# A change to a kernel

A Trainium2 kernel in Tile. Each change is traced through the code before it is run; then its result is given, and at the end why.

## The inputs

The reference program's inputs, by name, type and shape:

~~~text
L0_attn_a_x: float32 [1, 2048, 128]
L0_attn_a_w_attn: float32 [384, 128]
L0_attn_a_b_attn: float32 [384]
L0_attn_a_w_proj: float32 [128, 128]
L0_attn_a_b_proj: float32 [128]
L0_attn_b_q_w: float32 [128, 128]
L0_attn_b_q_b: float32 [128]
L0_attn_b_k_w: float32 [128, 128]
L0_attn_b_k_b: float32 [128]
L0_attn_b_v_w: float32 [128, 128]
L0_attn_b_v_b: float32 [128]
L0_attn_b_o_w: float32 [128, 128]
L0_attn_b_o_b: float32 [128]
L0_attn_b_qn_scale: float32 [128]
L0_attn_b_kn_scale: float32 [128]
L0_ffn_router_w: float32 [16, 128]
L0_ffn_correction_bias: float32 [16]
L0_ffn_gate_w: float32 [16, 128, 32]
L0_ffn_up_w: float32 [16, 128, 32]
L0_ffn_down_w: float32 [16, 32, 128]
L0_ffn_shared_gate_w: float32 [256, 128]
L0_ffn_shared_up_w: float32 [256, 128]
L0_ffn_shared_down_w: float32 [128, 256]
L1_attn_a_qkv: float32 [128, 3, 16, 64]
L1_attn_a_out_w: float32 [16, 64, 128]
L1_attn_a_rpe_bias: float32 [16, 256]
L1_attn_b_Wq: float32 [128, 128]
L1_attn_b_bq: float32 [128]
L1_attn_b_Wk: float32 [128, 128]
L1_attn_b_bk: float32 [128]
L1_attn_b_Wv: float32 [128, 128]
L1_attn_b_bv: float32 [128]
L1_attn_b_Wo: float32 [128, 128]
L1_attn_b_bo: float32 [128]
L1_ffn_Wg: float32 [128, 8]
L1_ffn_W1: float32 [8, 128, 512]
L1_ffn_b1: float32 [8, 512]
L1_ffn_W2: float32 [8, 512, 128]
L1_ffn_b2: float32 [8, 128]
~~~

## The kernel

This version passes the check below. Parts that the changes do not touch are left out, as marked.

~~~python
from contextlib import ExitStack
import numpy as np
import concourse.bass as bass
import concourse.tile as tile
from concourse import mybir
from concourse.masks import make_identity
from concourse._compat import with_exitstack
F32 = mybir.dt.float32
BF16 = mybir.dt.bfloat16
I32 = mybir.dt.int32
AF = mybir.ActivationFunctionType
ALU = mybir.AluOpType
AX = mybir.AxisListType
PSUM = bass.MemoryType.PSUM
DRAM = bass.MemoryType.DRAM
P = 128
T = 2048
NT = T // P
C = 128
NB = T // 512
NH = 16
HD = 8
# ... lines 23 to 28 stand in the diff
WF = {"g": (0, 512), "u": (512, 1024), "sg": (1024, 1280), "su": (1280, 1536), "d": (1536, 2048), "sd": (2048, 2304), "r": (2304, 2320)}
WL = {"q": (0, 128), "k": (128, 256), "v": (256, 384), "o": (384, 512)}
PB_NAMES = ("a_q", "a_k", "b_q", "b_qs", "b_k", "b_ks", "b_qn", "b_kn", "l_q", "l_k", "l_v")
PB = {n: (i, i + 1) for i, n in enumerate(PB_NAMES)} | {"b1": (11, 43)}
RV = {"a_v": (0, 128), "a_o": (128, 256), "b_v": (256, 384), "b_o": (384, 512), "l_o": (512, 640), "corr": (640, 656)}
@with_exitstack
def tile_kernel(ctx, tc, x_in, w_a, w_b, w_f, w_l, pb_in, rv_in, rope, qkv, out_w, rpe_t, wg, w1, w2, b2, out, n_stages=8):
    nc = tc.nc
    const = ctx.enter_context(tc.tile_pool(name="const", bufs=1))
    ident = const.tile([P, P], F32, name="ident")
    make_identity(nc, ident)
    ones = const.tile([P, P], F32, name="ones")
    nc.gpsimd.memset(ones, 1.0)
    upper = const.tile([P, P], F32, name="upper")
    nc.gpsimd.affine_select(out=upper, in_=ones, compare_op=ALU.is_gt, fill=0.0, base=0, pattern=[[1, P]], channel_multiplier=-1)
    eps = const.tile([P, 1], F32, name="eps")
    nc.gpsimd.memset(eps, 1e-5)
    eps8 = const.tile([P, 1], F32, name="eps8")
    nc.gpsimd.memset(eps8, 1e-8)
    hmask = const.tile([P, NH], F32, name="hmask")
    nc.gpsimd.affine_select(out=hmask, in_=ones[:, :NH], compare_op=ALU.is_ge, fill=0.0, base=0, pattern=[[-HD, NH]], channel_multiplier=1)
    nc.gpsimd.affine_select(out=hmask, in_=hmask, compare_op=ALU.is_ge, fill=0.0, base=HD - 1, pattern=[[HD, NH]], channel_multiplier=-1)
    x = const.tile([P, NT, C], F32, name="x")
    for i in range(4):
        nc.sync.dma_start(x[:, 4 * i : 4 * i + 4, :], x_in[512 * i : 512 * i + 512, :].rearrange("(t p) c -> p t c", p=P))
    pb = const.tile([P, 43], F32, name="pb")
    nc.sync.dma_start(pb, pb_in)
    rv = const.tile([P, 656], F32, name="rv")
    nc.sync.dma_start(rv, rv_in.partition_broadcast(P))
    first = ctx.enter_context(ExitStack())
    w0 = first.enter_context(tc.tile_pool(name="w0", bufs=1))
# ... lines 60 to 63 left out
    wb = w0.tile([P, 768], F32, name="wb")
    nc.sync.dma_start(wb, w_b)
# ... lines 66 to 69 left out
    b2s = const.tile([8, C], F32, name="b2s")
    nc.sync.dma_start(b2s, b2)
    def col(t, table, name, a=0, b=None):
        lo, hi = table[name]
        return t[:, lo + a : (hi if b is None else lo + b)]
    turn = [0]
    def evacuate(dst, src):
        turn[0] += 1
        if turn[0] % 2:
            nc.vector.tensor_copy(dst, src)
        else:
            nc.scalar.copy(dst, src)
    def layernorm(pool, xln):
        stats = pool.tile([P, NT, 6], F32, name="ln_stats")
        mv = pool.tile([P, NT, 2], F32, name="ln_mv")
        for t in range(NT):
            nc.vector.bn_stats(stats[:, t, :], x[:, t, :])
            nc.vector.bn_aggr(mv[:, t, :], stats[:, t, :])
        sd = pool.tile([P, NT], F32, name="ln_sd")
        nc.scalar.activation(sd, mv[:, :, 1], AF.Sqrt, bias=eps)
        rs = pool.tile([P, NT], F32, name="ln_rs")
# ... lines 91 to 100 stand in the diff
                v = d[:, 512 * i : 512 * i + 512]
                flat = ps.rearrange("p a b -> p (a b)")
                if scale is None:
                    evacuate(v, flat)
                else:
                    nc.vector.tensor_scalar(v, flat, scale[n], None, ALU.mult)
    def normed_xT(pool, tmp, psum, tag):
        xT = pool.tile([P, T], F32, name="xT")
        xln = tmp.tile([P, NT, C], F32, name="xln")
        layernorm(tmp, xln)
        transposed(psum, xln, xT, tag)
        return xT
    def attention_a():
        with ExitStack() as st:
            pool = st.enter_context(tc.tile_pool(name="a_pool", bufs=1))
            dbl = st.enter_context(tc.tile_pool(name="a_dbl", bufs=2))
            small = st.enter_context(tc.tile_pool(name="a_small", bufs=4))
            p_sc = st.enter_context(tc.tile_pool(name="a_psc", bufs=2, space=PSUM))
            p_tp = st.enter_context(tc.tile_pool(name="a_ptp", bufs=2, space=PSUM))
            p_po = st.enter_context(tc.tile_pool(name="a_ppo", bufs=1, space=PSUM))
            p_mi = st.enter_context(tc.tile_pool(name="a_pmi", bufs=1, space=PSUM))
            kT = pool.tile([P, T], F32, name="a_kT")
            v = pool.tile([P, NT, C], F32, name="a_v")
            ssum = pool.tile([P, T], F32, name="a_ssum")
# ... lines 125 to 131 left out
            rows_i = pool.tile([P, 1], I32, name="a_rows_i")
# ... lines 133 to 139 left out
            nc.vector.tensor_scalar_mul(bk, col(pb, PB, "a_k"), S3)
            po = p_po.tile([P, 4, P], F32, name="a_po")
            nc.vector.memset(po, 0.0)
            with tc.tile_pool(name="a_tmp", bufs=1) as tmp:
                xT = normed_xT(pool, tmp, p_tp, "tp")
            probs = st.enter_context(tc.tile_pool(name="a_probs", bufs=6))
            for i in range(NB):
                ps = p_sc.tile([P, 1024], F32, name="k_ps", tag="sc")
                nc.tensor.matmul(ps[:, :512], lhsT=col(wa, WA, "k"), rhs=xT[:, 512 * i : 512 * i + 512], start=True, stop=True)
                nc.scalar.activation(kT[:, 512 * i : 512 * i + 512], ps[:, :512], AF.Identity, bias=bk, scale=S3)
            for i in range(NB):
                ps = p_tp.tile([P, 4, P], F32, name="v_ps", tag="tp")
                for u in range(4):
                    t = 4 * i + u
                    nc.tensor.matmul(ps[:, u, :], lhsT=xT[:, t * P : (t + 1) * P], rhs=col(wa, WA, "v"), start=True, stop=True)
                nc.vector.tensor_add(v[:, 4 * i : 4 * i + 4, :], ps, col(rv, RV, "a_v").unsqueeze(1).to_broadcast([P, 4, C]))
            ready = {}
            def prepare(t):
                q0, w = t * P, (t + 1) * P
                ps = p_mi.tile([P, P], F32, name="q_ps", tag="mi")
                nc.tensor.matmul(ps, lhsT=col(wa, WA, "q"), rhs=xT[:, q0:w], start=True, stop=True)
                qT = dbl.tile([P, P], F32, name="a_qT")
                nc.vector.tensor_scalar(qT, ps, col(pb, PB, "a_q"), None, ALU.add)
                qm = dbl.tile([P, NH, P], F32, name="a_qm")
                full = [P, NH, P]
                nc.gpsimd.tensor_mul(qm, qT.unsqueeze(1).to_broadcast(full), hmask.unsqueeze(2).to_broadcast(full))
                yield
                s0 = pool.tile([P, T], F32, name="a_s0")
                for c0 in range(0, w, 512):
                    c1 = min(c0 + 512, w)
                    ps = p_mi.tile([P, 512], F32, name="s0_ps", tag="mi")
                    nc.tensor.matmul(ps[:, : c1 - c0], lhsT=qm[:, 0, :], rhs=kT[:, c0:c1], start=True, stop=True)
                    if c0 < q0:
                        e = min(c1, q0)
                        nc.scalar.activation(s0[:, c0:e], ps[:, : e - c0], AF.Relu)
                    if c1 == w:
                        nc.vector.scalar_tensor_tensor(s0[:, q0:w], ps[:, q0 - c0 : w - c0], 0.0, lower, ALU.max, ALU.mult)
                    yield
                nc.vector.memset(s0[:, 0:1], 0.0)
                ff = dbl.tile([P, T], F32, name="a_ff")
                for c0 in range(0, w, 512):
                    c1 = min(c0 + 512, w)
                    ps = p_mi.tile([P, 512], F32, name="ff_ps", tag="mi")
                    nc.tensor.matmul(ps[:, : c1 - c0], lhsT=upper, rhs=s0[:, c0:c1], start=True, stop=(t == 0))
                    if t:
                        nc.tensor.matmul(ps[:, : c1 - c0], lhsT=ones, rhs=ssum[:, c0:c1], start=False, stop=True)
                    if c0 < q0:
                        e = min(c1, q0)
                        nc.scalar.copy(ff[:, c0:e], ps[:, : e - c0])
                    if c1 == w:
                        nc.vector.tensor_add(ff[:, q0:w], ps[:, q0 - c0 : w - c0], bigu)
# ... lines 191 to 194 left out
                if w > 3 * P:
                    keep = n_first if t == 3 else n_later
                    thr = small.tile([P, 1], I32, name="a_thr")
                    nc.vector.memset(thr, 0)
                    thr_f = thr.bitcast(F32)
                    junk = pool.tile([P, T], BF16, name="a_junk")
                    for bit in range(30, -1, -1):
                        cand = small.tile([P, 1], I32, name="a_cand")
                        nc.vector.tensor_scalar(cand, thr, 1 << bit, None, ALU.bitwise_or)
                        cnt = small.tile([P, 1], F32, name="a_cnt")
                        nc.vector.tensor_scalar(junk[:, :w], ffw, cand.bitcast(F32), None, ALU.is_lt, ALU.add, accum_out=cnt)
                        ok = small.tile([P, 1], I32, name="a_ok")
# ... lines 207 to 210 left out
                    nc.vector.tensor_scalar(junk[:, :w], ffw, thr_f, None, ALU.is_lt, ALU.add, accum_out=cnt)
                    room = small.tile([P, 1], F32, name="a_room")
                    nc.vector.tensor_sub(room, keep, cnt)
                    eq = pool.tile([P, T], F32, name="a_eq")
                    nc.vector.tensor_scalar(eq[:, :w], ffw, thr_f, None, ALU.is_equal)
                    yield
                    nth = pool.tile([P, T], F32, name="a_nth")
                    nc.vector.tensor_tensor_scan(nth[:, :w], eq[:, :w], eq[:, :w], 0.0, ALU.add, ALU.max)
                    yield
                    nc.vector.scalar_tensor_tensor(eq[:, :w], nth[:, :w], room, eq[:, :w], ALU.is_gt, ALU.mult)
                    yield
                    nc.vector.scalar_tensor_tensor(eq[:, :w], ffw, thr_f, eq[:, :w], ALU.is_gt, ALU.add)
                    yield
                    nc.vector.scalar_tensor_tensor(ffw, eq[:, :w], BIG, ffw, ALU.mult, ALU.add)
                    nc.vector.tensor_mul(ff[:, q0:w], ff[:, q0:w], offdiag)
                ready[t] = (qm, ff)
            def weigh(t, h, den):
                w = (t + 1) * P
                qm, ff = ready[t]
                s = dbl.tile([P, T], F32, name="a_s")
                mx = small.tile([P, 2], F32, name="a_mx")
                chunks = range(0, w, 1024)
                for n, c0 in enumerate(chunks):
                    c1 = min(c0 + 1024, w)
                    sc = p_sc.tile([P, 1024], F32, name="a_sc", tag="sc")
                    for b0 in range(c0, c1, 512):
                        b1 = min(b0 + 512, c1)
                        nc.tensor.matmul(sc[:, b0 - c0 : b1 - c0], lhsT=qm[:, h, :], rhs=kT[:, b0:b1], start=True, stop=True)
                    nc.vector.tensor_tensor_reduce(
                        out=s[:, c0:c1], in0=sc[:, : c1 - c0], in1=ff[:, c0:c1], scale=1.0, scalar=-3.0e38,
                        op0=ALU.subtract, op1=ALU.max, accum_out=mx[:, n : n + 1],
                    )
                nm = small.tile([P, 1], F32, name="a_nm")
                nc.vector.tensor_reduce(nm, mx[:, : len(chunks)], AX.X, ALU.max, negate=True)
                nc.scalar.activation(s[:, :w], s[:, :w], AF.Exp, bias=nm, accum_out=den[:, h : h + 1])
                return s
            def turned(s, nk):
                pT = probs.tile([P, NT, P], F32, name="a_pT")
                for k0 in range(0, nk, 4):
# ... lines 250 to 253 left out
                    nc.scalar.copy(pT[:, k0:k1, :], tp[:, : k1 - k0, :])
                return pT
            def mix(t, g, pTs, den, y):
                for k in range(t + 1):
                    for j in range(4):
                        h = 4 * g + j
                        nc.tensor.matmul(po[32 * j : 32 * j + HD, g, :], lhsT=v[:, k, h * HD : (h + 1) * HD], rhs=pTs[j][:, k, :], start=(k == 0), stop=(k == t))
                o = dbl.tile([P, P], F32, name="a_o")
                nc.scalar.copy(o, po[:, g, :])
                ps = p_mi.tile([P, P], F32, name="m_ps", tag="mi")
                nc.tensor.transpose(ps, o, ident)
                rd = small.tile([P, 4], F32, name="a_rd")
                nc.vector.reciprocal(rd, den[:, 4 * g : 4 * g + 4])
                nc.vector.tensor_mul(y[:, 4 * g : 4 * g + 4, :], ps.rearrange("p (j d) -> p j d", j=4)[:, :, 0:HD], rd.unsqueeze(2).to_broadcast([P, 4, HD]))
            def project(t, y):
                yps = p_mi.tile([P, P], F32, name="y_ps", tag="mi")
                nc.tensor.transpose(yps, y.rearrange("p h d -> p (h d)"), ident)
                yT = dbl.tile([P, P], F32, name="a_yT")
                nc.scalar.copy(yT, yps)
                ops = p_mi.tile([P, P], F32, name="o_ps", tag="mi")
                nc.tensor.matmul(ops, lhsT=yT, rhs=col(wa, WA, "o"), start=True, stop=True)
                nc.vector.tensor_add(x[:, t, :], x[:, t, :], ops)
                nc.vector.tensor_add(x[:, t, :], x[:, t, :], col(rv, RV, "a_o"))
            held = []
            state = {}
            def second(t, h, s):
                state["pT"][h % 4] = turned(s, t + 1)
                if h % 4 == 3:
                    mix(t, h // 4, state["pT"], *state[t])
                if h == NH - 1:
                    project(t, state.pop(t)[1])
                    ready.pop(t)
            for _ in prepare(0):
                pass
            state["pT"] = [None] * 4
            for t in range(NT):
                ahead = prepare(t + 1) if t + 1 < NT else iter(())
                den = small.tile([P, NH], F32, name="a_den")
                y = dbl.tile([P, NH, HD], F32, name="a_y")
                state[t] = (den, y)
                for h in range(NH):
                    held.append((t, h, weigh(t, h, den)))
                    if len(held) > 1:
                        second(*held.pop(0))
                    for _ in range(3):
                        next(ahead, None)
                for _ in ahead:
                    pass
            second(*held.pop(0))
    def attention_b():
        with ExitStack() as st:
# ... lines 305 to 373 stand in the diff
                for u in range(4):
                    nc.tensor.transpose(ps[:, u, :], o[:, u * P : (u + 1) * P], ident)
                heads = ps.rearrange("p u (j d) -> p u j d", j=4)
                rd = small.tile([P, 4, 4], F32, name="b_rd")
                nc.vector.tensor_scalar_add(rd, heads[:, :, :, HD], 1e-8)
                nc.vector.reciprocal(rd, rd)
                nc.vector.tensor_mul(
                    y[:, :, 4 * HD * g : 4 * HD * (g + 1)].rearrange("p u (j d) -> p u j d", j=4),
                    heads[:, :, :, 0:HD], rd.unsqueeze(3).to_broadcast([P, 4, 4, HD]),
                )
            def project(i, y):
                yps = p_mi.tile([P, 4, P], F32, name="y_ps", tag="mi")
                for u in range(4):
                    nc.tensor.transpose(yps[:, u, :], y[:, u, :], ident)
                yT = dbl.tile([P, 4, P], F32, name="b_yT")
                nc.vector.tensor_copy(yT, yps)
                ops = p_mi.tile([P, 4, P], F32, name="o_ps", tag="mi")
                for u in range(4):
                    nc.tensor.matmul(ops[:, u, :], lhsT=yT[:, u, :], rhs=col(wb, WB, "o"), start=True, stop=True)
# ... lines 393 to 419 stand in the diff
            pool = st.enter_context(tc.tile_pool(name="m_pool", bufs=1))
            dbl = st.enter_context(tc.tile_pool(name="m_dbl", bufs=2))
            p_h = st.enter_context(tc.tile_pool(name="m_ph", bufs=2, space=PSUM))
            p_o = st.enter_context(tc.tile_pool(name="m_po", bufs=2, space=PSUM))
            tri4 = pool.tile([P, NG, NG], F32, name="m_tri4")
            nc.gpsimd.affine_select(out=tri4, in_=ones[:, : NG * NG].rearrange("p (a b) -> p a b", a=NG), compare_op=ALU.is_gt, fill=0.0, base=0, pattern=[[1, NG], [-1, NG]], channel_multiplier=0)
            tri16 = pool.tile([P, NE, NE], F32, name="m_tri16")
            nc.gpsimd.memset(tri16, 1.0)
            nc.gpsimd.affine_select(out=tri16, in_=tri16, compare_op=ALU.is_gt, fill=0.0, base=0, pattern=[[1, NE], [-1, NE]], channel_multiplier=0)
            spread = pool.tile([NE, 512], F32, name="m_spread")
            nc.gpsimd.memset(spread, 1.0)
            nc.gpsimd.affine_select(out=spread, in_=spread, compare_op=ALU.is_ge, fill=0.0, base=0, pattern=[[1, 512]], channel_multiplier=-32)
            nc.gpsimd.affine_select(out=spread, in_=spread, compare_op=ALU.is_ge, fill=0.0, base=31, pattern=[[-1, 512]], channel_multiplier=32)
            with tc.tile_pool(name="m_tmp", bufs=1) as tmp:
                xT = normed_xT(pool, tmp, p_o, "o")
            with tc.tile_pool(name="m_rt", bufs=1) as rt:
                ps = p_o.tile([P, NT, NE], F32, name="r_ps", tag="o")
                for t in range(NT):
                    nc.tensor.matmul(ps[:, t, :], lhsT=xT[:, t * P : (t + 1) * P], rhs=col(wf, WF, "r"), start=True, stop=True)
                scores = rt.tile([P, NT, NE], F32, name="m_scores")
                nc.scalar.activation(scores, ps, AF.Sigmoid)
                sb = rt.tile([P, NT, NE], F32, name="m_sb")
                nc.vector.tensor_add(sb, scores, col(rv, RV, "corr").unsqueeze(1).to_broadcast([P, NT, NE]))
                sb4 = sb.rearrange("p t (g e) -> p (t g) e", e=4)
                pairs = rt.tile([P, NT * NG, 6], F32, name="m_pairs")
                for n, (a, b) in enumerate(((0, 1), (0, 2), (0, 3), (1, 2), (1, 3), (2, 3))):
# ... lines 446 to 448 left out
                def chosen(val, n, tri, k, nm):
# ... lines 450 to 452 left out
                    other = val.unsqueeze(2).to_broadcast(full)
                    own = val.unsqueeze(3).to_broadcast(full)
                    nc.vector.tensor_tensor(gt, other, own, ALU.is_gt)
                    nc.vector.tensor_tensor(eq, other, own, ALU.is_equal)
                    nc.vector.tensor_mul(eq, eq, tri.unsqueeze(1).to_broadcast(full))
                    nc.vector.tensor_add(gt, gt, eq)
                    rank = rt.tile([P, NT, n], F32, name="m_rank" + nm)
                    nc.vector.tensor_reduce(rank, gt, AX.X, ALU.add)
# ... lines 461 to 464 left out
                nc.vector.tensor_scalar(pen, gsel, 1.0, BIG, ALU.subtract, ALU.mult)
# ... lines 466 to 468 left out
                nc.vector.tensor_mul(sbm4, sb4, gsel.rearrange("p t g -> p (t g)").unsqueeze(2).to_broadcast(four))
                nc.vector.tensor_add(sbm4, sbm4, pen.rearrange("p t g -> p (t g)").unsqueeze(2).to_broadcast(four))
# ... lines 471 to 473 left out
                nc.vector.tensor_reduce(tot, comb, AX.X, ALU.add)
                nc.vector.tensor_scalar_add(tot, tot, 1e-20)
                nc.vector.reciprocal(tot, tot)
                nc.vector.tensor_mul(comb, comb, tot.unsqueeze(2).to_broadcast([P, NT, NE]))
                cT = pool.tile([NE, T], F32, name="m_cT")
                for i in range(NB):
# ... lines 480 to 483 left out
            for i in range(NB):
                blk = slice(512 * i, 512 * i + 512)
                hT = dbl.tile([P, 6, 512], F32, name="m_hT")
                for f in range(6):
                    gn, un, a = ("g", "u", 128 * f) if f < 4 else ("sg", "su", 128 * (f - 4))
                    gp = p_h.tile([P, 512], F32, name="m_gp")
                    nc.tensor.matmul(gp, lhsT=col(wf, WF, gn, a, a + 128), rhs=xT[:, blk], start=True, stop=True)
                    up = p_h.tile([P, 512], F32, name="m_up")
                    nc.tensor.matmul(up, lhsT=col(wf, WF, un, a, a + 128), rhs=xT[:, blk], start=True, stop=True)
                    gsb = dbl.tile([P, 512], F32, name="m_g")
                    nc.scalar.activation(gsb, gp, AF.Silu)
                    nc.vector.tensor_mul(hT[:, f, :], gsb, up)
                    if f < 4:
                        cp = p_h.tile([P, 512], F32, name="m_cp")
                        nc.tensor.matmul(cp, lhsT=spread[:, a : a + 128], rhs=cT[:, blk], start=True, stop=True)
                        nc.vector.tensor_mul(hT[:, f, :], hT[:, f, :], cp)
                op = p_o.tile([P, 4, C], F32, name="m_op", tag="o")
                for u in range(4):
                    for f in range(6):
                        w = col(wf, WF, "d", 128 * f, 128 * f + 128) if f < 4 else col(wf, WF, "sd", 128 * (f - 4), 128 * (f - 4) + 128)
# ... lines 504 to 506 left out
    def attention_c(wq, wo):
        D, NEAR = 64, 384
        with ExitStack() as st:
            pool = st.enter_context(tc.tile_pool(name="c_pool", bufs=1))
            dbl = st.enter_context(tc.tile_pool(name="c_dbl", bufs=2))
            small = st.enter_context(tc.tile_pool(name="c_small", bufs=4))
            dram = st.enter_context(tc.tile_pool(name="c_dram", bufs=1, space=DRAM))
            p_sc = st.enter_context(tc.tile_pool(name="c_psc", bufs=2, space=PSUM))
            p_tp = st.enter_context(tc.tile_pool(name="c_ptp", bufs=2, space=PSUM))
            p_po = st.enter_context(tc.tile_pool(name="c_ppo", bufs=1, space=PSUM))
            p_mi = st.enter_context(tc.tile_pool(name="c_pmi", bufs=1, space=PSUM))
            near = pool.tile([P, NH, NEAR], F32, name="c_near")
            far = pool.tile([P, NH], F32, name="c_far")
            with tc.tile_pool(name="c_tmp0", bufs=1) as tmp:
                rp = tmp.tile([P, 2, NH], F32, name="c_rp")
                nc.sync.dma_start(rp, rpe_t.rearrange("(c p) n -> p c n", p=P))
                tri = tmp.tile([P, 2, 256], F32, name="c_tri")
                nc.gpsimd.memset(tri, 1.0)
                nc.gpsimd.affine_select(out=tri, in_=tri, compare_op=ALU.is_ge, fill=0.0, base=255, pattern=[[-P, 2], [-1, 256]], channel_multiplier=-1)
                fps = p_mi.tile([P, NH], F32, name="f_ps", tag="mi")
# ... lines 527 to 529 left out
                cps = p_mi.tile([NH, 256], F32, name="c_ps", tag="mi")
                for c in range(2):
                    nc.tensor.matmul(cps, lhsT=rp[:, c, :], rhs=tri[:, c, :], start=(c == 0), stop=(c == 1))
                line = tmp.tile([NH, 512], F32, name="c_line")
                nc.vector.tensor_copy(line[:, 128:384], cps)
                nc.vector.tensor_copy(line[:, 0:128], line[:, 128:129].to_broadcast([NH, 128]))
                nc.vector.memset(line[:, 384:512], PAD)
                one_row = dram.tile([NH, 512], F32, name="c_one_row")
                nc.sync.dma_start(one_row, line)
                rows = dram.tile([P, NH * 512], F32, name="c_rows")
                nc.sync.dma_start(rows, one_row.rearrange("n m -> (n m)").partition_broadcast(P))
                at = rows[0:1, 127:128]
                nc.sync.dma_start(near, bass.AP(tensor=at.tensor, offset=at.offset, ap=[[NH * 512 - 1, P], [512, NH], [1, NEAR]]))
                xT = normed_xT(pool, tmp, p_tp, "tp")
            probs = st.enter_context(tc.tile_pool(name="c_probs", bufs=3))
# ... lines 545 to 548 left out
            def pair(hp):
                kT = dbl.tile([P, T], F32, name="c_kT")
                for i in range(NB):
                    ps = p_sc.tile([P, 1024], F32, name="k_ps", tag="sc")
                    nc.tensor.matmul(ps[:, :512], lhsT=wq[:, 1, hp * P : (hp + 1) * P], rhs=xT[:, 512 * i : 512 * i + 512], start=True, stop=True)
                    nc.vector.tensor_copy(kT[:, 512 * i : 512 * i + 512], ps[:, :512])
                v = dbl.tile([P, NT, P], F32, name="c_v")
                for i in range(NB):
                    ps = p_tp.tile([P, 4, P], F32, name="v_ps", tag="tp")
                    for u in range(4):
                        t = 4 * i + u
                        nc.tensor.matmul(ps[:, u, :], lhsT=xT[:, t * P : (t + 1) * P], rhs=wq[:, 2, hp * P : (hp + 1) * P], start=True, stop=True)
                    evacuate(v[:, 4 * i : 4 * i + 4, :], ps)
                return kT, v
            def queries(hp, t):
                ps = p_mi.tile([P, P], F32, name="q_ps", tag="mi")
                nc.tensor.matmul(ps, lhsT=wq[:, 0, hp * P : (hp + 1) * P], rhs=xT[:, t * P : (t + 1) * P], start=True, stop=True)
                qm = dbl.tile([P, 2, P], F32, name="c_qm")
                for e in range(2):
                    nc.vector.tensor_scalar(qm[:, e, :], ps, half[:, e : e + 1], None, ALU.mult)
                return qm
            def weigh(h, t, q, kT, den):
                q0, w = t * P, (t + 1) * P
                s = dbl.tile([P, T], F32, name="c_s")
                mx = small.tile([P, 4], F32, name="c_mx")
                split = max(0, w - NEAR)
                n = 0
                for c0 in range(0, w, 1024):
                    c1 = min(c0 + 1024, w)
                    sc = p_sc.tile([P, 1024], F32, name="c_sc", tag="sc")
                    for b0 in range(c0, c1, 512):
                        b1 = min(b0 + 512, c1)
                        nc.tensor.matmul(sc[:, b0 - c0 : b1 - c0], lhsT=q, rhs=kT[:, b0:b1], start=True, stop=True)
                    m = min(max(split, c0), c1)
                    if c0 < m:
                        nc.vector.tensor_scalar(s[:, c0:m], sc[:, : m - c0], far[:, h : h + 1], None, ALU.add, ALU.max, accum_out=mx[:, n : n + 1])
                        n += 1
                    if m < c1:
                        o = NEAR - P - q0
                        nc.vector.tensor_tensor_reduce(
                            out=s[:, m:c1], in0=sc[:, m - c0 : c1 - c0], in1=near[:, h, m + o : c1 + o], scale=1.0, scalar=-3.0e38,
                            op0=ALU.add, op1=ALU.max, accum_out=mx[:, n : n + 1],
                        )
                        n += 1
                nm = small.tile([P, 1], F32, name="c_nm")
                nc.vector.tensor_reduce(nm, mx[:, :n], AX.X, ALU.max, negate=True)
                nc.scalar.activation(s[:, :w], s[:, :w], AF.Exp, bias=nm, accum_out=den)
                return s
            def turned(s, nk):
                pT = probs.tile([P, NT, P], F32, name="c_pT")
                for k0 in range(0, nk, 4):
# ... lines 600 to 603 left out
                    evacuate(pT[:, k0:k1, :], tp[:, : k1 - k0, :])
                return pT
            def mix(hp, t, v, den, pTs):
                po = p_po.tile([P, P], F32, name="c_po")
                for k in range(t + 1):
                    for e in range(2):
                        nc.tensor.matmul(po[D * e : D * e + D, :], lhsT=v[:, k, D * e : D * e + D], rhs=pTs[e][:, k, :], start=(k == 0), stop=(k == t))
                o = dbl.tile([P, P], F32, name="c_o")
                nc.scalar.copy(o, po)
                ops = p_mi.tile([P, P], F32, name="m_ps", tag="mi")
                nc.tensor.transpose(ops, o, ident)
                rd = small.tile([P, 2], F32, name="c_rd")
                nc.vector.reciprocal(rd, den)
                y = dbl.tile([P, 2, D], F32, name="c_y")
                nc.vector.tensor_mul(y, ops.rearrange("p (e d) -> p e d", e=2), rd.unsqueeze(2).to_broadcast([P, 2, D]))
                yps = p_mi.tile([P, P], F32, name="y_ps", tag="mi")
                nc.tensor.transpose(yps, y.rearrange("p h d -> p (h d)"), ident)
                yT = dbl.tile([P, P], F32, name="c_yT")
                nc.scalar.copy(yT, yps)
                ops = p_mi.tile([P, P], F32, name="o_ps", tag="mi")
                nc.tensor.matmul(ops, lhsT=yT, rhs=wo[:, hp, :], start=True, stop=True)
                nc.vector.tensor_add(x[:, t, :], x[:, t, :], ops)
            held = []
            pTs = [None, None]
            def second(hp, t, e, v, den, s):
                pTs[e] = turned(s, t + 1)
                if e == 1:
                    mix(hp, t, v, den, pTs)
            for hp in range(NH // 2):
                kT, v = pair(hp)
                for t in range(NT):
                    qm = queries(hp, t)
# ... lines 636 to 641 left out
    def expert_choice(w1s, w2s, last):
        NE, K, FT = 8, 512, 4
        with ExitStack() as st:
            pool = st.enter_context(tc.tile_pool(name="e_pool", bufs=1))
            dbl = st.enter_context(tc.tile_pool(name="e_dbl", bufs=2))
            small = st.enter_context(tc.tile_pool(name="e_small", bufs=2))
            p_h = st.enter_context(tc.tile_pool(name="e_ph", bufs=3, space=PSUM))
            p_o = st.enter_context(tc.tile_pool(name="e_po", bufs=2, space=PSUM))
            p_c = st.enter_context(tc.tile_pool(name="e_pc", bufs=2, space=PSUM))
            with tc.tile_pool(name="e_tmp", bufs=1) as tmp:
                xT = normed_xT(pool, tmp, p_o, "o")
# ... lines 653 to 656 left out
            sc = pool.tile(full, F32, name="e_sc")
# ... lines 658 to 667 left out
            for bit in range(29, -1, -1):
# ... lines 669 to 672 left out
                cnt, _ = count(ge)
# ... lines 674 to 678 left out
            cnt, _ = count(sel)
# ... lines 680 to 683 left out
            _, cps = count(eq)
# ... lines 685 to 711 left out
            for i in range(NB):
                blk = slice(512 * i, 512 * i + 512)
# ... lines 714 to 728 left out
    def attention_d():
        with ExitStack() as st:
            pool = st.enter_context(tc.tile_pool(name="d_pool", bufs=1))
            dbl = st.enter_context(tc.tile_pool(name="d_dbl", bufs=2))
            p_q = st.enter_context(tc.tile_pool(name="d_pq", bufs=3, space=PSUM))
            p_o = st.enter_context(tc.tile_pool(name="d_po", bufs=2, space=PSUM))
            with tc.tile_pool(name="d_tmp", bufs=1) as tmp:
                xT = normed_xT(pool, tmp, p_o, "o")
            qT = pool.tile([P, T], F32, name="d_qT")
            ksum4 = pool.tile([P, NB], F32, name="d_ksum4")
            kv4 = pool.tile([P, NB], F32, name="d_kv4")
            def project(n, i):
                ps = p_q.tile([P, 512], F32, name="d_ps")
                nc.tensor.matmul(ps, lhsT=col(wl, WL, n), rhs=xT[:, 512 * i : 512 * i + 512], start=True, stop=True)
                return ps
            def feature(ps, bias, dst, accum):
# ... lines 745 to 747 left out
                pos = dbl.tile([P, 512], F32, name="d_pos")
                nc.vector.tensor_scalar(pos, ps, bias, 0.0, ALU.add, ALU.max)
                nc.vector.scalar_tensor_tensor(dst, pos, 1.0, neg, ALU.mult, ALU.add, accum_out=accum)
            for i in range(NB):
# ... lines 752 to 754 left out
                junk = dbl.tile([P, 512], F32, name="d_junk")
# ... lines 756 to 840 left out
def kernel(**inputs):
# ... lines 842 to 845 left out
    for name, a in _lay_out({k: np.asarray(v) for k, v in inputs.items()}).items():
        a = np.ascontiguousarray(a)
        arrays[f"in_{name}_dram"] = a
        args.append(nc.dram_tensor(f"in_{name}_dram", a.shape, mybir.dt.from_np(a.dtype), kind="ExternalInput").ap())
    args.append(nc.dram_tensor("out_0_dram", (T, C), F32, kind="ExternalOutput").ap())
# ... lines 851 to 854 left out
~~~

## The check

Each version is built for the chip and then run in the instruction-level simulator with its race detector on. The run must end, and the outputs must be finite and agree with the reference within bounds. A version can fail by a data race, a semaphore race, a deadlock, NaN or inf, wrong values, a read of memory that it has not written, or a refusal by the build. The simulator fills memory that was never written with NaN and refuses most reads of bytes that still belong to an earlier tile. Tile gives a tile its slot at its first write; tiles of one tag take their slots in the order in which the code first writes them, while other ready work may be reordered; a deadlock over slots is found when the kernel is built. The race detector takes semaphore waits and drains, with what follows from them, as order. Queue order serves between TensorE's matmuls and transposes, except in the row-tile case below; on another engine it does not order a compute instruction's write after an earlier compute instruction's read, whatever the distance. It also counts as data races, when nothing orders them, two engines on one PSUM bank and 32-partition quadrant, reads included; two matmuls from different row tiles of one tiling mode into one bank and quadrant; and two Pool instructions in which different Q7 cores both read or both write the same 16 partitions, the cores being counted from each operand's start partition. A wait on an engine's compute instruction covers its earlier compute instructions. Most reads of SBUF or PSUM bytes last written under another tensor's name are refused, padding included.

## Change 1, to the kernel above

~~~diff
--- before.py
+++ after.py
@@ -23,6 +23,7 @@
 BUDGET = 408
 BIG = 1.0e30
 PAD = -30000.0
+SR = 9 * HD
 S3 = 1.0 / float(np.sqrt(8.0))
 WA = {"q": (0, 128), "k": (128, 256), "v": (256, 384), "o": (384, 512)}
 WB = {"q": (0, 128), "qs": (128, 256), "k": (256, 384), "ks": (384, 512), "v": (512, 640), "o": (640, 768)}
@@ -91,10 +92,47 @@
         nc.vector.reciprocal(rs, sd)
         for t in range(NT):
             nc.vector.tensor_scalar(xln[:, t, :], x[:, t, :], mv[:, t, 0:1], rs[:, t : t + 1], ALU.subtract, ALU.mult)
-    def transposed(psum, src, dst, tag, scale=None):
+    def layernorm_stats(pool):
+        stats = pool.tile([P, NT, 6], F32, name="ln_stats")
+        mv = pool.tile([P, NT, 2], F32, name="ln_mv")
+        for t in range(NT):
+            nc.vector.bn_stats(stats[:, t, :], x[:, t, :])
+            nc.vector.bn_aggr(mv[:, t, :], stats[:, t, :])
+        return mv
+    def inv_sqrt(pool, val, add, name):
+        a = pool.tile([P, NT], F32, name=name + "_a")
+        y = pool.tile([P, NT], F32, name=name)
+        z = pool.tile([P, NT], F32, name=name + "_z")
+        nc.vector.tensor_scalar_add(a, val, add)
+        nc.vector.tensor_scalar(z.bitcast(I32), a.bitcast(I32), 1, None, ALU.logical_shift_right)
+        nc.vector.tensor_scalar(y.bitcast(I32), z.bitcast(I32), -1, 0x5F3759DF, ALU.mult, ALU.add)
+        for _ in range(4):
+            nc.vector.tensor_mul(z, y, y)
+            nc.vector.scalar_tensor_tensor(z, z, -0.5, a, ALU.mult, ALU.mult)
+            nc.vector.scalar_tensor_tensor(y, z, 1.5, y, ALU.add, ALU.mult)
+        return y
+    def split3(pool, val, scr, n):
+        shape = [P, val.shape[-1]]
+        p = [pool.tile(shape, BF16, name=f"sp{j}") for j in range(3)]
+        r = pool.tile(shape, F32, name="sp_r")
+        nc.scalar.copy(p[0], val)
+        nc.vector.tensor_sub(r, val, p[0])
+        nc.scalar.copy(p[1], r)
+        nc.vector.tensor_sub(p[2], r, p[1])
+        for j in range(3):
+            nc.sync.dma_start(scr[j], p[j])
+    def read_stack(dst, scr, n):
+        w = scr.shape[-1]
+        at = scr[0, 0:1, 0:1]
+        for a in range(3):
+            for b in range(3):
+                part = a if n == "q" else b
+                src = bass.AP(tensor=at.tensor, offset=at.offset + part * P * w, ap=[[w, HD], [HD * w, NH], [1, w]])
+                nc.sync.dma_start(dst[24 * a + 8 * b : 24 * a + 8 * b + 8], src)
+    def transposed(psum, src, dst, tag, banks=1, scale=None):
         dsts = dst if isinstance(dst, list) else [dst]
         for i in range(NB):
-            ps = psum.tile([P, 4, P], F32, name="tr_ps", tag=tag)
+            ps = psum.tile([P, banks, 4, P], F32, name="tr_ps", tag=tag)[:, 0]
             for u in range(4):
                 nc.tensor.transpose(ps[:, u, :], src[:, 4 * i + u, :], ident)
             for n, d in enumerate(dsts):
@@ -305,69 +343,81 @@
             pool = st.enter_context(tc.tile_pool(name="b_pool", bufs=1))
             dbl = st.enter_context(tc.tile_pool(name="b_dbl", bufs=2))
             small = st.enter_context(tc.tile_pool(name="b_small", bufs=4))
+            dram = st.enter_context(tc.tile_pool(name="b_dram", bufs=1, space=DRAM))
             p_sc = st.enter_context(tc.tile_pool(name="b_psc", bufs=2, space=PSUM))
             p_po = st.enter_context(tc.tile_pool(name="b_ppo", bufs=1, space=PSUM))
-            p_mi = st.enter_context(tc.tile_pool(name="b_pmi", bufs=2, space=PSUM))
-            qT = pool.tile([P, T], F32, name="b_qT")
-            kT = pool.tile([P, T], F32, name="b_kT")
+            p_mi = st.enter_context(tc.tile_pool(name="b_pmi", bufs=1, space=PSUM))
+            kst = pool.tile([SR, NH, T], BF16, name="b_kst")
+            qst = [None] * NB
             v = pool.tile([P, NT, NH, HD + 1], F32, name="b_v")
             nc.gpsimd.memset(v[:, :, :, HD : HD + 1], 1.0)
-            pos = [p_po.tile([P, 512], F32, name=f"b_po{n}") for n in range(2)]
-            for po in pos:
-                nc.vector.memset(po, 0.0)
+            po = p_po.tile([P, 512], F32, name="b_po")
+            nc.vector.memset(po, 0.0)
             with tc.tile_pool(name="b_tmp", bufs=1) as tmp, tc.tile_pool(name="b_tmp2", bufs=2) as tmp2:
                 cs = tmp.tile([P, 2, T], F32, name="b_cs")
                 for h in range(NH):
                     nc.sync.dma_start(cs[HD * h : HD * h + HD, :, :], rope)
-                xln = tmp.tile([P, NT, C], F32, name="b_xln")
-                layernorm(tmp, xln)
+                wr = tmp.tile([P, 512], F32, name="b_wr")
+                nc.vector.tensor_scalar(wr[:, 0:256], wb[:, 0:256], col(pb, PB, "b_qn"), None, ALU.mult)
+                nc.vector.tensor_scalar(wr[:, 256:512], wb[:, 256:512], col(pb, PB, "b_kn"), None, ALU.mult)
+                mv = layernorm_stats(tmp)
+                rs = inv_sqrt(tmp, mv[:, :, 1], 1e-5, "b_rs")
+                ms = tmp.tile([P, NT], F32, name="b_ms")
+                nc.vector.tensor_mul(ms, mv[:, :, 1], rs)
+                nc.vector.tensor_mul(ms, ms, rs)
+                rr = inv_sqrt(tmp, ms, 1e-8, "b_rr")
+                irr = tmp.tile([P, NT], F32, name="b_irr")
+                nc.vector.scalar_tensor_tensor(irr, ms, 1e-8, rr, ALU.add, ALU.mult)
+                nc.vector.tensor_mul(rs, rs, rr)
+                xr = tmp.tile([P, NT, C], F32, name="b_xr")
+                for t in range(NT):
+                    nc.vector.tensor_scalar(xr[:, t, :], x[:, t, :], mv[:, t, 0:1], rs[:, t : t + 1], ALU.subtract, ALU.mult)
                 xT = tmp.tile([P, T], F32, name="b_xT")
-                transposed(p_mi, xln, xT, "mi")
-                sq = tmp.tile([P, NT], F32, name="b_sq")
-                for t in range(NT):
-                    junk = tmp2.tile([P, C], F32, name="b_junk")
-                    nc.scalar.activation(junk, xln[:, t, :], AF.Square, accum_out=sq[:, t : t + 1])
-                nc.scalar.activation(sq, sq, AF.Sqrt, bias=eps8, scale=1.0 / C)
-                rr = tmp.tile([P, NT], F32, name="b_rr")
-                nc.vector.reciprocal(rr, sq)
-                nc.vector.tensor_mul(xln, xln, rr.unsqueeze(2).to_broadcast([P, NT, C]))
-                xq = tmp.tile([P, T], F32, name="b_xq")
-                xk = tmp.tile([P, T], F32, name="b_xk")
-                transposed(p_mi, xln, [xq, xk], "mi", scale=[col(pb, PB, "b_qn"), col(pb, PB, "b_kn")])
-                for dst, src, n in ((kT, xk, "k"), (qT, xq, "q")):
-                    for i in range(NB):
-                        blk = slice(512 * i, 512 * i + 512)
-                        ps = p_sc.tile([P, 2, 512], F32, name="qk_ps", tag="sc")
-                        for u, m in enumerate((n, n + "s")):
-                            nc.tensor.matmul(ps[:, u, :], lhsT=col(wb, WB, m), rhs=src[:, blk], start=True, stop=True)
-                        rot = tmp2.tile([P, 512], F32, name="b_rot")
-                        nc.vector.scalar_tensor_tensor(rot, ps[:, 1, :], col(pb, PB, "b_" + n + "s"), cs[:, 1, blk], ALU.add, ALU.mult)
-                        nc.vector.scalar_tensor_tensor(dst[:, blk], ps[:, 0, :], col(pb, PB, "b_" + n), cs[:, 0, blk], ALU.add, ALU.mult)
-                        nc.vector.tensor_add(dst[:, blk], dst[:, blk], rot)
+                transposed(p_sc, xr, xT, "sc", 3)
+                def part_rows(n, i, out_tile):
+                    blk = slice(512 * i, 512 * i + 512)
+                    c0 = {"q": 0, "k": 256}[n]
+                    ps = p_sc.tile([P, 3, 512], F32, name="qk_ps", tag="sc")
+                    for u in range(2):
+                        nc.tensor.matmul(ps[:, u, :], lhsT=wr[:, c0 + 128 * u : c0 + 128 * u + 128], rhs=xT[:, blk], start=True, stop=True)
+                    rot = tmp2.tile([P, 512], F32, name="b_rot")
+                    y = tmp2.tile([P, 512], F32, name="b_y")
+                    nc.vector.scalar_tensor_tensor(rot, ps[:, 1, :], col(pb, PB, "b_" + n + "s"), cs[:, 1, blk], ALU.add, ALU.mult)
+                    nc.vector.scalar_tensor_tensor(y, ps[:, 0, :], col(pb, PB, "b_" + n), cs[:, 0, blk], ALU.add, ALU.mult)
+                    nc.vector.tensor_add(y, y, rot)
+                    scr = dram.tile([3, P, 512], BF16, name=f"b_scr_{n}{i}")
+                    split3(tmp2, y, scr, n)
+                    if out_tile is not None:
+                        read_stack(out_tile, scr, n)
+                    return scr
+                for i in range(NB):
+                    part_rows("k", i, kst[:, :, 512 * i : 512 * i + 512])
+                scr_q = [part_rows("q", i, None) for i in range(NB)]
+                def load_q(i):
+                    qst[i] = dbl.tile([SR, NH, 512], BF16, name="b_qst")
+                    read_stack(qst[i], scr_q[i], "q")
+                load_q(0)
                 for i in range(NB):
                     ps = p_mi.tile([P, 4, P], F32, name="v_ps", tag="mi")
                     for u in range(4):
                         t = 4 * i + u
                         nc.tensor.matmul(ps[:, u, :], lhsT=xT[:, t * P : (t + 1) * P], rhs=col(wb, WB, "v"), start=True, stop=True)
                     for u in range(4):
-                        nc.vector.tensor_add(
+                        nc.vector.scalar_tensor_tensor(
                             v[:, 4 * i + u, :, 0:HD],
-                            ps[:, u, :].rearrange("p (h d) -> p h d", h=NH),
-                            col(rv, RV, "b_v").rearrange("p (h d) -> p h d", h=NH),
+                            ps[:, u, :].rearrange("p (h d) -> p h d", h=NH), irr[:, 4 * i + u : 4 * i + u + 1],
+                            col(rv, RV, "b_v").rearrange("p (h d) -> p h d", h=NH), ALU.mult, ALU.add,
                         )
-            probs = st.enter_context(tc.tile_pool(name="b_probs", bufs=6))
-            def weigh(g, j2, k, qm):
-                sc = p_sc.tile([P, 2, 512], F32, name="b_sc", tag="sc")
-                for u in range(2):
-                    nc.tensor.matmul(sc[:, u, :], lhsT=kT[:, k * P : (k + 1) * P], rhs=qm[:, 2 * j2 + u, :], start=True, stop=True)
-                pT = probs.tile([P, 2, 512], F32, name="b_pT")
-                nc.scalar.activation(pT, sc, AF.Sigmoid, scale=S3)
+            probs = st.enter_context(tc.tile_pool(name="b_probs", bufs=4))
+            def weigh(units):
+                n = len(units)
+                sc = p_sc.tile([P, 3, 512], F32, name="b_sc", tag="sc")
+                for u, (i, h, k) in enumerate(units):
+                    nc.tensor.matmul(sc[:, u, :], lhsT=kst[:, h, k * P : (k + 1) * P], rhs=qst[i][:, h, :], start=True, stop=True)
+                pT = probs.tile([P, 3, 512], F32, name="b_pT")
+                nc.scalar.activation(pT[:, :n, :], sc[:, :n, :], AF.Sigmoid, scale=S3)
                 return pT
-            def mix(po, g, j2, k, pT):
-                for u in range(2):
-                    j = 2 * j2 + u
-                    nc.tensor.matmul(po[32 * j : 32 * j + HD + 1, :], lhsT=v[:, k, 4 * g + j, :], rhs=pT[:, u, :], start=(k == 0), stop=(k == NT - 1))
-            def divide(po, g, y):
+            def divide(g, y):
                 o = dbl.tile([P, 512], F32, name="b_o")
                 nc.vector.tensor_copy(o, po)
                 ps = p_mi.tile([P, 4, P], F32, name="m_ps", tag="mi")
@@ -393,27 +443,29 @@
                 xs = x[:, 4 * i : 4 * i + 4, :]
                 nc.vector.tensor_add(xs, xs, ops)
                 nc.vector.tensor_add(xs, xs, col(rv, RV, "b_o").unsqueeze(1).to_broadcast([P, 4, C]))
+            ys = [None] * NB
+            def mix(units, pT):
+                for u, (i, h, k) in enumerate(units):
+                    j = h % 4
+                    nc.tensor.matmul(po[32 * j : 32 * j + HD + 1, :], lhsT=v[:, k, h, :], rhs=pT[:, u, :], start=(k == 0), stop=(k == NT - 1))
+                    if k == NT - 1 and j == 3:
+                        if h == 3:
+                            ys[i] = dbl.tile([P, 4, C], F32, name="b_y")
+                        divide(h // 4, ys[i])
+                        if h == NH - 1:
+                            project(i, ys[i])
+            order = [(i, 4 * g + j, k) for i in range(NB) for g in range(4) for k in range(NT) for j in range(4)]
             held = []
-            def second(i, g, k, j2, y, pT):
-                po = pos[(4 * i + g) % 2]
-                mix(po, g, j2, k, pT)
-                if k == NT - 1 and j2 == 1:
-                    divide(po, g, y)
-                    if g == 3:
-                        project(i, y)
-            for i in range(NB):
-                y = dbl.tile([P, 4, C], F32, name="b_y")
-                for g in range(4):
-                    qm = dbl.tile([P, 4, 512], F32, name="b_qm")
-                    for j in range(4):
-                        nc.gpsimd.tensor_scalar(qm[:, j, :], qT[:, 512 * i : 512 * i + 512], hmask[:, 4 * g + j : 4 * g + j + 1], None, ALU.mult)
-                    for k in range(NT):
-                        for j2 in range(2):
-                            held.append((i, g, k, j2, y, weigh(g, j2, k, qm)))
-                            if len(held) > 2:
-                                second(*held.pop(0))
+            for n in range(0, len(order), 3):
+                units = order[n : n + 3]
+                for i, h, k in units:
+                    if h == 0 and k == 0 and i + 1 < NB:
+                        load_q(i + 1)
+                held.append((units, weigh(units)))
+                if len(held) > 1:
+                    mix(*held.pop(0))
             for unit in held:
-                second(*unit)
+                mix(*unit)
     def moe():
         NE, NG = 16, 4
         with ExitStack() as st:
~~~

### Trace

1. Hunks in order.
 - `SR = 9 * HD` = 72.
 - New helpers `layernorm_stats`, `inv_sqrt`, `split3`, `read_stack`; `transposed` gains `banks`.
 - attention_b setup: a DRAM pool, `p_mi` to one buffer, one `po`, `kst` [72,16,2048] BF16, `qst` [72,16,512] BF16 in `dbl`.
 - Normalisation folded into `xr`, `wr`, `irr`; q and k go through DRAM scratch.
 - `weigh` takes three units per [P,3,512] PSUM tile; `probs` has 4 buffers.
 - `mix` works per unit, and a flat `order` of 1024 units is walked by threes, with `load_q(i + 1)` inside.

2. `transposed`: callers such as `transposed(psum, xln, xT, tag)` get banks=1, so the tile is [P,1,4,P] and `[:, 0]` is [P,4,P], one bank as before. The only caller that used `scale` was attention_b, and it no longer passes it. With banks=3 the view is bank 0 of the three-bank "sc" tile, the same size as `qk_ps` and `b_sc`; unwritten banks are not read.

3. PSUM: "sc" is 3 banks × 2 = 6, `b_po` 1, "mi" 1, which makes 8 of 8. Each matmul output `sc[:, u, :]` is 512 fp32, one bank.

4. SBUF bytes per partition. `kst` 65536, `v` 9216, `qst` 2×16384, and `b_o`, `b_yT`, `b_y` 4096 each sum to 119808. `b_tmp`: cs 16384, wr 2048, xr 8192, xT 8192, statistics about 1100. `b_tmp2`: rot 4096, y 4096, sp 3×2048, sp_r 4096, or 18432. That is about 174200. Visible const tiles add about 13000; wa, wb, wf and wl by their tables 16448. The total is near 199 KiB against about 208 KiB usable. Some allocation lines are left out, so this is not exact, but the printed lines leave about 9 KiB. `probs` (24 KiB) opens after both temporary pools close.

5. `inv_sqrt`: does int32 arithmetic ruin the seed? The shift is a bit operation and exact. `-1, 0x5F3759DF, ALU.mult, ALU.add` runs in fp32, exact only below 2^24, as the Trainium skill's VectorE page says. For a = 1: z = 0x1FC00000, result near 0x3F7759DF ≈ 0.966, off by at most some tens of integer steps, far below the seed's own 3 percent. Newton: z = y·y, z = -0.5·z·a, y = (z+1.5)·y, four times, takes 3e-2 to about 2e-3, 4e-6 and then fp32 rounding. The rounding is harmless.

6. Algebra. `ms` = var·rs² is the mean square of the old xln. `rr` = 1/sqrt(ms+1e-8), as the removed Sqrt with `eps8` gave. `rs*rr` scales x into `xr`. `wr[:, 0:256]` covers q and qs with b_qn per input channel, 256:512 covers k and ks with b_kn; channels are the contraction partitions, so moving the scale into the weights is equal. For v, `irr` = (ms+1e-8)·rr = 1/rr undoes the second norm per token. Column 4i+u of `irr` matches tokens on the partitions of `ps[:, u, :]`. The values agree.

7. Split and stack. `p[0]`, `p[1]`, `p[2]` hold successive bf16 residues, about 24 bits. The scratch is [3,128,512]. The read AP has offset part·128·512 and steps [512,8],[4096,16],[1,512], so element (d,h,t) is row 8h+d, the right head and feature; the last address 7·512+15·4096+511 = 65535 stays in the part. Rows 24a+8b to +8 run 0..71 with no gap. q uses part a, k part b, so the 72-row contraction gives all nine products. S3 is still in the Sigmoid. Heads are now separated by layout, so removing `hmask` here loses nothing.

8. Who orders the DRAM write before the read? `split3` writes `scr[j]` and `read_stack` reads through a hand-built AP on `at.tensor`. The Trainium skill's DMA page says two DMAs are not ordered by a queue, so a completion wait is required. The AP carries the DRAM tile's own tensor and an offset inside it, so the dependency tracking sees the three writes and places the waits. Each (n,i) has its own scratch tile, hence no scratch reuse. All three reads of a part come after its write in the code, `scr_q` included.

9. Legality of operands: the bf16 matmul has 72 partitions from 0 on both sides and fp32 output; `tensor_sub(p[2], r, p[1])` mixes dtypes on VectorE, which computes in fp32. New vector operations have at most one PSUM input: `ps`, with `irr` and `rv` in SBUF. No new accumulation ends in bf16. DMAs touch only SBUF and DRAM.

10. qst slots: is there a cycle? 256 units make a block; 256 = 85·3+1, so group 85 holds units 255, 256, 257. Unit 256 triggers `load_q(2)` before `weigh`, while unit 255 still reads `qst[0]`, whose slot `qst[2]` needs. The load must wait for that later-coded matmul. That matmul needs `qst[0]`, `kst` and an "sc" slot, and the other two units need `qst[1]`; none needs `qst[2]`. A tile's release depends on all its accessors, and only the DMA's issue waits, with nothing behind it on that queue that that matmul needs. Group 170 (units 510, 511, 512) repeats this with `qst[3]` on `qst[1]`'s slot. So the write follows the last read, without a cycle.

11. Trips through `held`: group 0 is weighed, then group 1, then group 0 is mixed; at most two pT of four and the two "sc" slots suffice. The last group is n=1023 with one unit: only bank 0 is written and only `pT[:, :1]` read.

12. `po`: four heads write partitions 32j..32j+8, different quadrants, and start at k=0 clears only its own quadrant. On silicon inactive partitions keep their data, by the PSUM page; the opening memset supplies zeros, so the full-width copy reads written bytes. At k=15, j=3 `divide` copies `po` before the next head's first matmul in the code, even when both are in one group (units 63, 64, 65), so the tracked write-after-read waits. Rows span all 128 partitions of v and pT, so no differing row tiles share the bank.

13. The single "mi" slot: m_ps is read into `y`, y_ps into yT, and o_ps into x, each before the next tile's first write. `ys[i]` is created at h=3 and complete at h=15, then projected.

14. Forecast: no certain fault was found. The riskiest access is `load_q(i + 1)` ahead of the last read of the slot's old tile; it closes because `sc[:, u, :]` for unit 255 needs only `qst[0]`, which releases the slot. Residual risk lies in the unprinted allocations and the hand-built DRAM AP. The version is expected to pass.

Verdict before the run: it passes the check (chance of passing: 77 in 100).

### Result

The version passed the check.

## Why change 1 passed

A near version was refused by the build:

~~~text
AssertionError: tensor_scalar on nc.gpsimd: op0=add and op1=pow must each be one of bypass, add, subtract, mult, max, min, is_equal, is_gt, is_ge, is_le, is_lt, the Pool engine's TENSOR_SCALAR op set (neuron-cc: NCC_IXCG966 "Instruction engine check failed (Pool)"; a bit-vector op pair is a Vector-engine-only form there, NCC_IBIR766). not_equal and the bit-vector ops run on nc.vector.tensor_scalar; divide, pow, mod and abs_max on neither engine's tensor_scalar
  line 902, in kernel: tile_kernel(tc, *args)
  line 828, in tile_kernel: fn()
  line 362, in attention_b: rs = inv_sqrt(tmp, mv[:, :, 1], 1e-5, "b_rs")
[cut]
~~~

From that version to this one:

~~~diff
--- before.py
+++ after.py
@@ -101,12 +101,14 @@
         return mv
     def inv_sqrt(pool, val, add, name):
-        shape = [P, NT]
-        y = pool.tile(shape, F32, name=name)
-        z = pool.tile(shape, F32, name=name + "_z")
-        nc.gpsimd.tensor_scalar(y, val, add, -0.5, ALU.add, ALU.pow)
-        nc.vector.scalar_tensor_tensor(z, val, add, y, ALU.add, ALU.mult)
-        nc.vector.tensor_mul(z, z, y)
-        nc.vector.tensor_scalar(z, z, -0.5, 1.5, ALU.mult, ALU.add)
-        nc.vector.tensor_mul(y, y, z)
+        a = pool.tile([P, NT], F32, name=name + "_a")
+        y = pool.tile([P, NT], F32, name=name)
+        z = pool.tile([P, NT], F32, name=name + "_z")
+        nc.vector.tensor_scalar_add(a, val, add)
+        nc.vector.tensor_scalar(z.bitcast(I32), a.bitcast(I32), 1, None, ALU.logical_shift_right)
+        nc.vector.tensor_scalar(y.bitcast(I32), z.bitcast(I32), -1, 0x5F3759DF, ALU.mult, ALU.add)
+        for _ in range(4):
+            nc.vector.tensor_mul(z, y, y)
+            nc.vector.scalar_tensor_tensor(z, z, -0.5, a, ALU.mult, ALU.mult)
+            nc.vector.scalar_tensor_tensor(y, z, 1.5, y, ALU.add, ALU.mult)
         return y
     def split3(pool, val, scr, n):
~~~

The easiest place to break is `inv_sqrt`, which must form 1/sqrt(val + add) from operations the build accepts. The near version wrote `nc.gpsimd.tensor_scalar(y, val, add, -0.5, ALU.add, ALU.pow)`. The message refuses it because op1=pow is outside the Pool engine's op set, and it adds that pow runs on neither engine's `tensor_scalar`. By the message, then, moving that same line to `nc.vector` would not have been enough.

This version drops pow. `nc.vector.tensor_scalar(z.bitcast(I32), a.bitcast(I32), 1, None, ALU.logical_shift_right)` uses a bit-vector op on the engine the message names for it, and the next line pairs mult with add. The rule that decides the case comes from the message.

The values hold as well. The VectorE skill page says integer arithmetic is fp32 and exact only below 2^24. At a = 1 the shift gives 0x1FC00000 and the seed is near 0x3F7759DF, about 0.966; rounding moves it by under 100 integer steps. Newton's error is about 1.5e², so 3.4e-2 becomes about 1.7e-3, then 4.5e-6, then fp32 rounding, inside the four trips.

The other exposed place is `load_q(i + 1)`, coded before unit 255 reads `qst[0]`; that matmul needs nothing of `qst[2]`, so no cycle forms. A run on a chip is not run.

The trace in hindsight. The forecast was right. Step 5 carried the most weight: it closed the values of `inv_sqrt`, the function the near version's refusal concerns. It did not test whether each op is allowed on its engine, and step 9 checked partitions, PSUM inputs and dtypes but not op pairs, so that risk was left unclosed; step 14 named `load_q(i + 1)` as riskiest instead.

Step 4 rested on left-out allocations, step 2's claim about callers on left-out lines, and step 8 on how the builder tracks a hand-built AP. The pass settles, for this check, the fit in space, the order of scratch write before read, and the absence of a slot cycle at units 256 and 512. It settles nothing about a chip.

To carry over. When a change moves a root or power off the activation path, check each op0 and op1 against what that engine's `tensor_scalar` accepts, and then check a bit-trick seed for fp32 rounding of integers above 2^24.
